# A change to a kernel

A Trainium2 kernel in raw Bass. Each change is traced through the code before it is run; then its result is given, and at the end why.

## The inputs

The reference program's inputs, by name, type and shape:

~~~text
L0_attn_hidden_states: float32 [4, 256, 512]
L0_attn_Wq: float32 [512, 512]
L0_attn_Wk: float32 [128, 512]
L0_attn_Wv: float32 [128, 512]
L0_attn_Wo: float32 [512, 512]
L0_ffn_w_gate: float32 [8, 170, 64]
L0_ffn_w_up: float32 [8, 170, 64]
L0_ffn_w_down: float32 [8, 64, 170]
L1_attn_Wq: float32 [512, 512]
L1_attn_Wk: float32 [512, 512]
L1_attn_Wv: float32 [512, 512]
L1_attn_Wo: float32 [512, 512]
L1_ffn_qweight: int32 [64, 512]
L1_ffn_qzeros: int32 [4, 64]
L1_ffn_scales: float16 [4, 512]
L1_ffn_g_idx: int32 [512]
L1_ffn_bias: float16 [512]
L2_attn_Wq: float32 [512, 512]
L2_attn_Wk: float32 [512, 128]
L2_attn_Wv: float32 [512, 128]
L2_attn_Wo: float32 [512, 512]
L2_ffn_w1: float32 [1792, 512]
L2_ffn_w1_scale: float32 [14, 4]
L2_ffn_w3: float32 [1792, 512]
L2_ffn_w3_scale: float32 [14, 4]
L2_ffn_w2: float32 [512, 1792]
L2_ffn_w2_scale: float32 [4, 14]
L3_attn_Wq: float32 [512, 512]
L3_attn_Wk: float32 [512, 128]
L3_attn_Wv: float32 [512, 128]
L3_attn_Wo: float32 [512, 512]
L3_ffn_U1: float32 [512, 128]
L3_ffn_V1: float32 [128, 2752]
L3_ffn_U2: float32 [1376, 128]
L3_ffn_V2: float32 [128, 512]
L3_ffn_b1: float32 [2752]
L3_ffn_b2: float32 [512]
~~~

## The kernel

This version passes the check below. Parts that the changes do not touch are left out, as marked.

~~~python
from contextlib import ExitStack
import concourse.bass as bass
import numpy as np
from concourse import mybir
F32 = mybir.dt.float32
F32R = mybir.dt.float32r
BF16 = mybir.dt.bfloat16
F16 = mybir.dt.float16
I32 = mybir.dt.int32
ALU = mybir.AluOpType
ACT = mybir.ActivationFunctionType
AX = mybir.AxisListType
P = 128
D = 512
KC = D // P
SEQS, SEQ = 4, 256
TILES = SEQS * SEQ // P
# ... lines 18 to 20 left out
UH = 16
GROUPS = UH // 4
# ... lines 23 to 25 left out
CAUSAL = [True, False, True, True]
ROPE = [True, False, True, True]
ROPE_BASE = {0: 10000.0, 2: 500000.0, 3: 10000.0}
EPS = 1e-5
SPLIT = 16
# ... lines 31 to 37 stand in the diff
HC2 = 14
HC3 = 11
INTER3 = 1376
# ... lines 41 to 46 left out
def octonion_table():
    s = np.zeros((8, 8, 8), np.float32)
# ... lines 49 to 95 left out
def unit(r, U):
    return 2 * r + U // UNITS, U % UNITS
def group(r, G):
    return 2 * r + G // (UNITS * GROUPS), G % (UNITS * GROUPS)
# ... lines 100 to 120 left out
        self.sem = ctx.enter_context(nc.semaphore(name))
        self.per_layer = per_layer
    def at(self, layer, n):
        return self.sem, sum(self.per_layer[:layer]) + n
class Banks:
    def __init__(self, nc, ctx):
        self.ps = ctx.enter_context(nc.psum_tensor("bank", [P, 8, 512], F32))
# ... lines 128 to 130 left out
        self.where = {}
        self.holder = [None] * 8
    def claim(self, key, bank, n=1):
        earlier = [self.emptied(k) for k in dict.fromkeys(self.holder[bank:bank + n]) if k is not None]
        self.where[key] = (bank, self.uses[bank], n)
# ... lines 136 to 138 left out
    def tensor(self, key):
        bank, _, n = self.where[key]
        return self.ps[:, bank, :] if n == 1 else self.ps[:, bank:bank + n, :]
    def filled(self, key):
        bank, use, _ = self.where[key]
        return self.full[bank], use + 1
    def emptied(self, key):
        bank, use, _ = self.where[key]
        return self.free[bank], use + 1
    def fills(self, key):
        return self.full[self.where[key][0]]
    def empties(self, key):
        return self.free[self.where[key][0]]
def program(nc, a, out):
    ctx = ExitStack()
    with ctx:
        def sem(name):
            return ctx.enter_context(nc.semaphore(name))
        base = 16512
        top = [base]
        names = {}
        def place(name, shape, dt, at=None):
            size = 2 if dt in (BF16, F16) else 4
            n = size
            for s in shape[1:]:
                n *= s
            n = (n + 31) // 32 * 32
            off = top[0] if at is None else at[0]
            t = nc.alloc_sbuf_tensor_at(name, shape, dt, offset=off)
            if at is None:
                top[0] += n
            else:
                at[0] += n
            names[name] = (off, n)
            return t
        def place_both(name, shape, at=None):
            whole = place(f"{name}_whole", shape, F32, at)
            return whole, nc.alloc_sbuf_tensor_at(name, shape, F32R, offset=names[f"{name}_whole"][0])
        x = place("x", [P, TILES, D], F32)
        gate = place("gate", [P, TILES, D], F32)
# ... lines 179 to 186 stand in the diff
        moments = place("moments", [P, TILES, 2], F32)
        vareps = place("vareps", [P, TILES], F32)
        minus_half = place("minus_half", [P, TILES], F32)
# ... lines 190 to 219 left out
        at = [WA]
        Wqkv1 = [place(f"Wqkv1_{hh}", [P, KC, 768], F32, at) for hh in range(2)]
        of_run = {}
        def attention_set(l, where, probs1):
            w = AttentionBuffers()
            kh = 4 if GQA[l] else UH
            w.kn = kh // 2
            w.vh = kh + 1 if GQA[l] else UH
            def put(kind, shape, dt, step=None, n=2):
                if (l // 2, kind, str(shape), dt) not in of_run:
                    at = [R + where[kind]]
# ... lines 231 to 256 left out
            w.negmaxT = put("negmaxT", [UH, SEQ], F32R)
            w.scaled = put("scaled", [P, SEQ // 32, 32], F32)
            w.recip = put("recip", [P, 2, SEQ // 32], F32, n=1)[0]
            return w
        first = {"qstack": WP - R, "kstack": WP - R + 8192, "rope_cos": WP - R + 10240, "rope_sin": WP - R + 12800,
                 "qT": 0, "kT": 8192, "qT_step": 16384, "kT_slots": UH // 2, "scaled": 32768, "pvT": 34816, "recip": 82560, "ring": 53248,
                 "pv": 65536, "V": 67712, "V_step": 2624, "V_heads": UH, "qk": 78208, "negmax": 82304,
                 "negmaxT": 82624, "probs": 84672}
        second = {"qT": 61440, "kT": 69632, "qT_step": -61440, "kT_slots": 2, "pv": 71680, "probs": 12288, "ring": 24576,
                  "qstack": 73728, "kstack": 81920, "rope_cos": 83968, "rope_sin": 86528, "qk": 89088,
                  "V": 91648, "V_step": 864, "V_heads": 5, "scaled": 95104, "pvT": 97152, "recip": 99456, "negmax": 99200, "negmaxT": 99520}
        after_first = 101056
        A = [attention_set(0, first, 0), attention_set(1, first, 0), attention_set(2, second, P), attention_set(3, second, P)]
        ctx_whole, ctx_lo, ctx_hi = [], [], []
        for r, where in enumerate((first, second)):
            at = [R + where["ring"]]
            whole, lo = place_both(f"ctxT{r}_lo", [P, RING, SEQ], at)
            ctx_whole.append(whole)
            ctx_lo.append(lo)
            ctx_hi.append(place(f"ctxT{r}_hi", [P, RING, SEQ], F32R, at))
# ... lines 277 to 287 left out
        for l, at_silu, at_h in ((0, hidden_from, [hidden_from + 4096 * (i + 1) for i in range(HBUFS[0])]),
                                 (2, WA, [WA + 4096, WA + 8192, R + second["ring"], R + second["ring"] + 4096]),
                                 (3, R + second["kstack"], [R + second["kstack"] + 4096, R + second["qstack"],
                                                            R + second["qstack"] + 4096, R + second["qT"],
                                                            R + second["qT"] + 4096])):
            silu[l], h_hi[l], h_whole[l], h_lo[l] = hidden_places(l, [at_silu], at_h)
        at = [R]
# ... lines 295 to 297 left out
        tscale = place("tscale", [P, 3], F32, at)
        tinv = place("tinv", [P, 3], F32, at)
        rounder = place("rounder", [P, 1], F32, at)
# ... lines 301 to 308 stand in the diff
                    for m in range(2)]
        at = [from_xT_lo]
        W1n = place("W1n", [P, KC, D], I32, at)
# ... lines 312 to 316 left out
        at = [from_xT_lo + 8192]
# ... lines 318 to 328 left out
        at = [from_zq]
        W1h = [place(f"W1h{i}", [P, D], F16, at) for i in range(2)]
        assert at[0] == from_xT_lo + 16384
        at = [R + after_first]
# ... lines 333 to 335 left out
        at = [names["ctxT0_hi"][0]]
        tanh1 = [place(f"tanh1_{i}", [P, D], F32, at) for i in range(2)]
        at = [R + 102496]
# ... lines 339 to 350 left out
        at = [WB]
# ... lines 352 to 362 left out
        at = [R + 10240]
        PT_lo.append(place("PT_lo1", [P, 512], F32R, at))
        at = [R]
# ... lines 366 to 369 left out
        at = [from_xT_hi]
# ... lines 371 to 373 left out
        at = [from_xT_lo]
        half3 = [place(f"half3_{i}", [P, 512], F32, at) for i in range(2)]
        splits3 = [("U1", slice(None)), ("U2", slice(None)), ("V2", slice(None)),
                   ("V1", slice(0, 4)), ("V1", slice(4, 8)), ("V1", slice(8, HC3))]
# ... lines 378 to 380 left out
        B = Banks(nc, ctx)
# ... lines 382 to 384 left out
        const_in = sem("constants_loaded")
# ... lines 386 to 392 left out
        w2_in = [sem(f"ffn2_chunk_loaded{i}") for i in range(W2BUFS)]
        m_rows = [sem(f"max_rows_placed{i}") for i in range(2)]
        out_done = sem("output_stored")
# ... lines 396 to 402 stand in the diff
        ln_rstd = mark("row_rstd", [SEQS] * 4)
        xn_ready = mark("rows_normalised", [TILES] * 4)
        xT_high = mark("xT_high", [TILES, 0, TILES, TILES])
# ... lines 406 to 439 left out
        ctx_low = mark("context_low", [4 * SEQS, 0, 4 * SEQS, 4 * SEQS])
        rope_part = mark("rope_parts", [32, 0, 32, 32])
        rope_done = mark("rope_done", [16, 0, 16, 16])
# ... lines 443 to 451 stand in the diff
            n, j = divmod(e, HIDDEN_CHUNKS[l])
            if j == HIDDEN_CHUNKS[l] - 1:
                return B.filled(("out", l, 4 * n + 3) if l != 3 else ("low2", n))
# ... lines 455 to 472 left out
        def _(pe):
            mm = nc.tensor.matmul
            passed = {}
            def claim(key, bank, n=1):
                ps, earlier = B.claim(key, bank, n)
                for emptied, value in earlier:
                    if passed.get(emptied, 0) < value:
                        pe.wait_ge(emptied, value)
                        passed[emptied] = value
# ... lines 482 to 493 left out
            def half_chunk(l, e, which, bank):
                n, j = divmod(e, HIDDEN_CHUNKS[l])
                tok = slice(n * 512, (n + 1) * 512)
                if which == 0:
                    if l == 0 and e == 0:
                        pe.wait_ge(*xT_high.at(0, 4))
                    elif l != 3 and j == 0:
                        for t in range(4 * n, 4 * n + 4):
                            pe.wait_ge(*B.emptied(("xT", l, t)))
# ... lines 503 to 508 left out
                    if l == 3 and j == 0:
                        pe.wait_ge(*B.emptied(("low", n)))
# ... lines 511 to 530 left out
                for c, (lh, rh) in enumerate(terms):
                    if l == 0 and e == 0 and which == 0 and c == KC:
                        for t in range(4):
                            pe.wait_ge(*B.emptied(("xT", 0, t)))
# ... lines 535 to 570 left out
            def weight_sum(m):
# ... lines 572 to 574 left out
                mm(ps[:, 0:1], ones[:], absum[:, m:m + 1], start=True, stop=True).then_inc(B.fills(key), 1)
            def low_rank_in(n):
                key = ("low", n)
                ps = claim(key, QKV_BANK)
                for t in range(4 * n, 4 * n + 4):
                    pe.wait_ge(*B.emptied(("xT", 3, t)))
# ... lines 581 to 587 left out
            def low_rank_out(n):
                if n == 0:
                    pe.wait_ge(*B.emptied(("low2", 0)))
# ... lines 591 to 593 left out
                for t in range(4 * n, 4 * n + 4):
                    tok = slice((t % 4) * P, (t % 4 + 1) * P)
# ... lines 596 to 599 left out
                    if t == 5:
                        pe.wait_ge(*B.emptied(("low2", 1)))
                    ps = B.tensor(key)
                    mm(ps[:], zh, W3_hi["V2"][:], start=False, stop=False)
                    mm(ps[:], zh, W3_lo["V2"][:], start=False, stop=False)
                    mm(ps[:], zl, W3_hi["V2"][:], start=False, stop=True).then_inc(B.fills(key), 1)
            def output_bias(t, bank):
# ... lines 607 to 609 left out
                mm(ps[:], ones_row[:], b2_hi[:], start=True, stop=False)
                mm(ps[:], ones_row[:], b2_lo[:], start=False, stop=False)
            def group_values(c):
                if c == 0:
                    pe.wait_ge(*deq.at(1, 12))
                for which, src in ((0, zf), (1, sf)):
                    key = ("group", c, which)
                    ps = claim(key, which)
                    mm(ps[:], onehot[:, c * P:(c + 1) * P], src[:], start=True, stop=True).then_inc(B.fills(key), 1)
            def tile1(t, bank):
# ... lines 620 to 625 left out
                for c in range(KC):
                    mm(ps[:], x1_hi[t % 2][:, c, :], W1[:, c, :], start=(c == 0), stop=False)
                    mm(ps[:], x1_lo[t % 2][:, c, :], W1[:, c, :], start=False, stop=False)
                mm(ps[:], ones16[:], bias1[:], start=False, stop=True).then_inc(B.fills(key), 1)
            def project(l, u, tau, bank, between=None):
                t, hh = 2 * (u // 2) + tau, u % 2
                if u < 2 and tau == 0:
                    if GQA[l]:
                        pe.wait_ge(*wqkv_low.at(l, 2 * u + 2))
# ... lines 635 to 641 stand in the diff
                    ps = claim(key, bank + (key[0] == "v"))
                    terms = []
                    for c in range(KC):
                        tok = slice(t * P, (t + 1) * P)
# ... lines 646 to 651 left out
                    for c, (lh, rh) in enumerate(terms):
                        if between is not None and c == len(terms) // 2:
                            between()
                        ins = mm(ps[:, 0:width], lh, rh, start=(c == 0), stop=(c == len(terms) - 1))
                    ins.then_inc(B.fills(key), 1)
            def turn_stacks(l, u, half):
                turn_queries(l, u, half, QKV_BANK)
                turn_keys(l, u, half, *KEYS_BANKS[GQA[l]])
            def turn_queries(l, u, half, bank):
                for tau in range(2):
                    i = 2 * u + tau
                    pe.wait_ge(*pads.at(l, PADS[l]))
                    pe.wait_ge(*stack_hi.at(l, HI * (i + 1)))
                    pe.wait_ge(*stack_lo.at(l, 2 * (i + 1)))
                    key = ("qT", l, u, tau, half)
                    ps = claim(key, bank + tau)
                    for p in range(4):
                        ins = nc.tensor.transpose(ps[:, p * P:(p + 1) * P].bitcast(F32R),
                                                  A[l].qstack[tau][:, 8 * half + 2 * p:8 * half + 2 * p + 2, :]
                                                  .rearrange("p h s -> p (h s)"), ident_r[:])
                    ins.then_inc(B.fills(key), 1)
            def turn_keys(l, u, half, bank, banks=1):
                n = A[l].kn // 2
                key = ("kT", l, u, half)
# ... lines 676 to 679 left out
                for tau in range(2):
                    for p in range(n):
                        ins = nc.tensor.transpose(ps[:, tau, p * P:(p + 1) * P].bitcast(F32R),
                                                  A[l].kstack[tau][:, n * half + p, :, :].rearrange("p h s -> p (h s)"),
                                                  ident_r[:])
                ins.then_inc(B.fills(key), 1)
            def scores_rows(r, G, qb, banks=None):
                l, gi = group(r, G)
                u, g = divmod(gi, GROUPS)
                if g % 2 == 0 and qb == 0:
                    for tau in range(2):
                        pe.wait_ge(*B.emptied(("qT", l, u, tau, g // 2)))
                    pe.wait_ge(*B.emptied(("kT", l, u, g // 2)))
                nk = (qb + 1) * P if CAUSAL[l] else SEQ
                key = ("S", l, u, g, qb)
                ps = claim(key, *(banks or ROWS[qb]))
                for pl in range(2):
                    for par in range(2):
                        half = slice(64 * par, 64 * par + 64)
                        ins = mm(ps[:, par, pl * nk:(pl + 1) * nk], A[l].qT[u % 2][half, 2 * g + pl, qb * P:(qb + 1) * P],
                                 A[l].kT[u % 2][half, key_slot(l, g, pl), 0:nk], start=(pl == 0),
                                 stop=(pl == 1 and not CAUSAL[l]))
                if CAUSAL[l]:
# ... lines 703 to 711 stand in the diff
                ps = claim(key, MAX_BANK[GQA[l]] if bank is None else bank)
                pe.wait_ge(*B.emptied(("S", l, u, GROUPS - 1, 1)))
                for qb in range(2):
                    ins = nc.tensor.transpose(ps[0:UH, qb * P:(qb + 1) * P], A[l].negmax[u % 2][:, qb, :], ident[:])
                ins.then_inc(B.fills(key), 1)
            def scores_cols(l, u, g, kb):
                if g == 0 and kb == 1:
                    pe.wait_ge(m_rows[u % 2], 32 * (4 * l + u // 2 + 1))
                q0 = kb * P if CAUSAL[l] else 0
                nq = SEQ - q0
                key = ("ST", l, u, g, kb)
                if not GQA[l] and kb == 1:
                    halves = [claim(key + (par,), COLS[kb][0] + par) for par in range(2)]
                    for pl in range(2):
                        for par in range(2):
                            r = slice(64 * par, 64 * par + 64)
                            ins = mm(halves[par][:, pl * nq:(pl + 1) * nq], A[l].kT[u % 2][r, key_slot(l, g, pl), kb * P:(kb + 1) * P],
                                     A[l].qT[u % 2][r, 2 * g + pl, q0:SEQ], start=True, stop=True)
                            if pl == 1:
                                ins.then_inc(B.fills(key + (par,)), 1)
                    return
                ps = claim(key, *COLS[kb])
                for pairs in ((0, 2),) if GQA[l] else ((0, 1), (1, 2)):
                    n = pairs[1] - pairs[0]
                    for par in range(2):
# ... lines 737 to 753 stand in the diff
                    q0 = kb * P if CAUSAL[l] else 0
                    for i in range(4):
                        kv = 2 * (i // 2) + g // 2 if GQA[l] else 8 * (i // 2) + 2 * g + i % 2
                        ins = mm(ps[32 * i:32 * i + 32, q0:SEQ], A[l].Vflat[u % 4][:, (kb * A[l].vh + kv) * CELL:(kb * A[l].vh + kv) * CELL + 32],
                                 A[l].probs[gi % 2][kb][:, i, q0 - kb * A[l].probs1:],
                                 start=(kb == 0), stop=(kb == 1))
                ins.then_inc(B.fills(key), 1)
            def project_out(l, b, tau, bank):
# ... lines 762 to 770 left out
                for c in range(KC):
                    n = (2 * UNITS * (l % 2) + 4 * b + c) % RING
                    tok = slice(tau * P, (tau + 1) * P)
# ... lines 774 to 779 left out
                for c, (lh, rh) in enumerate(terms):
                    ins = mm(ps[:], lh, rh, start=(c == 0), stop=(c == len(terms) - 1))
                ins.then_inc(B.fills(key), 1)
            def slot(r, G):
                U, g = divmod(G, GROUPS)
                l, u = unit(r, U)
# ... lines 786 to 791 left out
                if g == 0 and U + 1 < RUN:
                    turn_stacks(*unit(r, U + 1), 1)
                    filled_out = True
                if g == 2 and U + 2 < RUN:
                    turn_stacks(*unit(r, U + 2), 0)
# ... lines 797 to 954 left out
        def _(act):
# ... lines 956 to 986 left out
            def gate_silu(l, e):
# ... lines 988 to 990 left out
                if e >= 2:
                    act.wait_ge(*B.emptied(("up", l) + divmod(e - 2, HIDDEN_CHUNKS[l])))
# ... lines 993 to 1004 left out
            def hidden_high(l, e):
                act.wait_ge(*B.emptied(("up", l) + divmod(e, HIDDEN_CHUNKS[l])))
                nc.scalar.activation(h_hi[l][e % HBUFS[l]][:], h_whole[l][e % HBUFS[l]][:], copy).then_inc(h_high.sem, 1)
            def gate_tanh(l, e):
# ... lines 1009 to 1011 left out
                if e >= 2:
                    act.wait_ge(*B.emptied(("up", l) + divmod(e - 2, HIDDEN_CHUNKS[l])))
# ... lines 1014 to 1021 left out
            def out_tile(l, t):
# ... lines 1023 to 1025 left out
                if l == 1:
                    if t >= 2:
                        act.wait_ge(*B.emptied(("out", l, t - 2)))
                    nc.scalar.activation(tanh1[t % 2][:], B.tensor(key), ACT.Tanh, scale=0.5).then_inc(tanh_done.sem, 1)
                    return
                if l == 3:
                    dst = silu3[t % 2][:]
                    if t >= 2:
                        act.wait_ge(*gated.at(l, t - 1))
                else:
                    dst = gate[:, t, :]
                nc.scalar.activation(dst, B.tensor(key), ACT.Silu, **kw).then_inc(B.empties(key), 1)
# ... lines 1038 to 1040 left out
            def split_tile1(t):
# ... lines 1042 to 1045 left out
                act.wait_ge(*B.emptied(("xT", 1, t)))
# ... lines 1047 to 1057 left out
            def low_rank_high(key, dst):
                act.wait_ge(*B.filled(key))
                nc.scalar.activation(dst, B.tensor(key), copy).then_inc(pz_high.sem, 1)
# ... lines 1061 to 1180 left out
            def stack_high(l, u, tau):
# ... lines 1182 to 1185 left out
                else:
                    act.wait_ge(*B.emptied(("qkv", l, u, tau)))
                    src = A[l].qk[i % 2]
                qs = A[l].qstack[tau][:]
                ks = A[l].kstack[tau][:].rearrange("p n h s -> p (n h) s")
                n = 2 * A[l].kn
                if earlier(l, u):
                    act.wait_ge(*B.filled(("kT", *earlier(l, u), 1)))
                    act.wait_ge(*B.filled(("qT", *earlier(l, u), 1, 1)))
                dst = qs[:, :, 0:48].rearrange("p h (s d) -> p h s d", d=SPLIT)[:, :, 0:3:2, :]
                nc.scalar.activation(dst, src[:, 0:UH, :].unsqueeze(2).to_broadcast([P, UH, 2, HD]), copy).then_inc(stack_hi.sem, 1)
                nc.scalar.activation(ks[:, :, 0:32].rearrange("p n (s d) -> p n s d", d=SPLIT),
                                     src[:, UH:UH + n, :].unsqueeze(2).to_broadcast([P, n, 2, HD]), copy).then_inc(stack_hi.sem, 1)
# ... lines 1199 to 1210 left out
            def exponentials(r, G, kb):
                l, gi = group(r, G)
                u, g = divmod(gi, GROUPS)
                if G >= 2:
                    act.wait_ge(*B.filled(("PV", *group(r, G - 2))))
                q0 = kb * P if CAUSAL[l] else 0
                nq = SEQ - q0
                key = ("ST", l, u, g, kb)
                if not GQA[l] and kb == 1:
                    for par in range(2):
                        half = key + (par,)
                        act.wait_ge(*B.filled(half))
                        nc.scalar.activation(A[l].probs[gi % 2][kb][:, 2 * par:2 * par + 2, :],
                                             B.tensor(half).rearrange("p (h q) -> p h q", h=2),
                                             ACT.Exp, scale=0.25).then_inc(B.empties(half), 1)
# ... lines 1226 to 1230 left out
            def take_pv(r, G):
                l, gi = group(r, G)
# ... lines 1233 to 1237 left out
                nc.scalar.activation(A[l].pv[:, gi % 2, :], B.tensor(key)[:, 0:SEQ], copy).then_inc(B.empties(key), 1)
# ... lines 1239 to 1292 left out
            nc.scalar.activation(ident_r[:], ident[:], copy).then_inc(mask_set.sem, 1)
# ... lines 1294 to 1306 left out
        def _(dve):
# ... lines 1308 to 1331 left out
            def scale_rows(l, b):
                dve.wait_ge(*ln_rstd.at(l, b + 1))
                for t in (2 * b, 2 * b + 1):
                    dst, src = xn[t][:], x[:, t, :]
                    if l == 1:
                        dst = xn[t][:].rearrange("p (s r) -> p r s", s=8)
# ... lines 1338 to 1340 left out
            def weight_mean(m):
# ... lines 1342 to 1346 left out
                dve.wait_ge(*B.emptied(key))
# ... lines 1348 to 1364 left out
            def ternary(i0, i1):
# ... lines 1366 to 1368 left out
                for m, k in pieces0[i0:i1]:
# ... lines 1370 to 1376 left out
                    for c in range(KC):
                        j = 2 * (c ^ k)
                        dst = W0[m][:, c, 2 * k * WIDTH0:(2 * k + 2) * WIDTH0].rearrange("p (k o) -> p k o", k=2)
# ... lines 1380 to 1405 left out
            def dequantise(c):
                kz, ks = ("group", c, 0), ("group", c, 1)
# ... lines 1408 to 1410 left out
                dve.wait_ge(*B.emptied(kz))
                dve.wait_ge(*B.filled(ks))
                if c >= 2:
                    dve.wait_ge(*deq_done.at(1, c - 1))
                v.tensor_tensor(W1h[c % 2][:], W1f[:, c, :], B.tensor(ks)[:], ALU.mult).then_inc(B.empties(ks), 1)
                dve.wait_ge(*B.emptied(ks))
# ... lines 1417 to 1428 left out
            def hidden(l, e):
                n, j = divmod(e, HIDDEN_CHUNKS[l])
                key = ("up", l, n, j)
                dve.wait_ge(*B.emptied(("gate", l, n, j)))
# ... lines 1433 to 1447 left out
            def hidden_tanh(l, e):
# ... lines 1449 to 1452 left out
                if l == 2:
                    v.scalar_tensor_tensor(t, t, 1.0, B.tensor(gk), ALU.add, ALU.mult).then_inc(B.empties(gk), 1)
                    dve.wait_ge(*B.emptied(gk))
                else:
                    dve.wait_ge(*B.emptied(gk))
# ... lines 1458 to 1475 left out
            def low_rank_low(i, key, high, dst):
                dve.wait_ge(*pz_high.at(3, i + 1))
                v.tensor_tensor(dst, B.tensor(key), high.bitcast(F32), ALU.subtract).then_inc(B.empties(key), 1)
# ... lines 1479 to 1482 left out
            def gate_rows(l, t):
                dve.wait_ge(*B.emptied(("O", l, t // 2, t % 2)))
                dve.wait_ge(*B.emptied(("out", l, t)))
# ... lines 1486 to 1492 left out
            def ffn0():
# ... lines 1494 to 1496 left out
                for e in range(2 * HC0):
# ... lines 1498 to 1500 left out
                    if e + 2 in LATE_ROWS:
                        row_statistics(0, LATE_ROWS[e + 2][0] // 2)
                    if e + 1 in LATE_ROWS:
# ... lines 1504 to 1511 stand in the diff
                    for t in LATE_ROWS.get(e, ()):
                        transposed_low(0, t)
                    if HC0 < e <= HC0 + 4:
# ... lines 1515 to 1522 left out
                for half in range(2):
                    take_key_stacks(0, 0, half)
# ... lines 1525 to 1612 left out
            def rope(l, u, tau):
                i = 2 * u + tau
                dve.wait_ge(*B.emptied(("qkv", l, u, tau)))
# ... lines 1616 to 1630 left out
            def row_max(r, G, qb):
                l, gi = group(r, G)
                u, g = divmod(gi, GROUPS)
                nk = (qb + 1) * P if CAUSAL[l] else SEQ
# ... lines 1635 to 1639 left out
            def take_key_stacks(l, u, half):
                key = ("kT", l, u, half)
                dve.wait_ge(*B.filled(key))
                if GQA[l]:
                    v.tensor_copy(A[l].kT[u % 2][:, A[l].key_step * half, :], B.tensor(key)[:, 0:SEQ]).then_inc(B.empties(key), 1)
                else:
                    n = A[l].kn // 2
                    dst = A[l].kT[u % 2][:, n * half:n * half + n, :]
                    v.tensor_copy(dst.rearrange("p s (t q) -> p t s q", t=2),
                                  B.tensor(key).rearrange("p t (s q) -> p t s q", s=n)).then_inc(B.empties(key), 1)
            def take_max(l, u):
                key = ("mT", l, u)
                dve.wait_ge(*B.filled(key))
                v.tensor_copy(A[l].negmaxT[u % 2][:], B.tensor(key)[0:UH, 0:SEQ]).then_inc(B.empties(key), 1)
            def turn_values(r, q):
                l, qi = pair(r, q)
                for gi in (2 * qi, 2 * qi + 1):
                    dve.wait_ge(*B.emptied(("PV", l, gi)))
# ... lines 1658 to 1671 left out
            def residual(l, b, tau):
# ... lines 1673 to 1675 left out
                dve.wait_ge(*B.emptied(("out", l, t)))
# ... lines 1677 to 1681 left out
                if l == 1 and b == SEQS - 1:
                    dve.wait_ge(*B.emptied(key))
# ... lines 1684 to 1761 left out
        def _(pool):
            gp = nc.gpsimd
            def inverse_deviation(l, b):
                pool.wait_ge(*ln_var.at(l, b + 1))
                gp.tensor_tensor(rstd[:, 2 * b:2 * b + 2], vareps[:, 2 * b:2 * b + 2], minus_half[:, 0:2],
                                 ALU.pow).then_inc(ln_rstd.sem, 1)
            def add_rows(l, b, tau):
                t = 2 * b + tau
                pool.wait_ge(*B.emptied(("O", l, b, tau)))
                gp.tensor_tensor(x[:, t, :], x[:, t, :], gate[:, t, :], ALU.add).then_inc(x_done.sem, 1)
            def weights_low(l, i):
                pool.wait_ge(*w_high.at(l, i + 1))
                if l == 2:
                    for k in range(0, 3 * KC, KC):
                        hi, whole, lo = (W[i % W2BUFS][:, k:k + KC, :] for W in (W2_hi, W2_whole, W2_lo))
                        ins = gp.tensor_tensor(lo, whole, hi.bitcast(F32), ALU.subtract)
                else:
                    hi, whole, lo = (part3(W, i) for W in (W3_hi, W3_whole, W3_lo))
                    ins = gp.tensor_tensor(lo, whole, hi.bitcast(F32), ALU.subtract)
                ins.then_inc(w_low.sem, 1)
            def hidden_low(e):
                pool.wait_ge(*h_high.at(3, e + 1))
                gp.tensor_tensor(h_lo[3][e % HBUFS[3]][:], h_whole[3][e % HBUFS[3]][:], h_hi[3][e % HBUFS[3]][:].bitcast(F32),
                                 ALU.subtract).then_inc(h_low.sem, 1)
            def wo_low_part(l, c):
                hi, whole, lo = wo_piece(l, c)
                pool.wait_ge(*wo_high.at(l, c + 1))
                gp.tensor_tensor(lo, whole, hi.bitcast(F32), ALU.subtract).then_inc(wo_low.sem, 1)
            def wqkv_low_part(l, p):
                hi, whole, lo = wqkv_piece(l, p)
                pool.wait_ge(*wqkv_high.at(l, p + 1))
# ... lines 1793 to 1803 stand in the diff
                    gp.memset(A[l + 1].V[i][:, :, :, HD + 1:CELL], 0.0).then_inc(pads.sem, 1)
                    gp.memset(A[l].V[i][:, :, 4, 0:HD], 0.0).then_inc(pads.sem, 1)
                    if not GQA[l + 1]:
                        gp.memset(A[l + 1].Vflat[i][:, 2 * A[l + 1].vh * CELL:], 0.0).then_inc(pads.sem, 1)
            def scale_context(r, q):
# ... lines 1809 to 1813 left out
                gp.tensor_tensor(A[l].scaled[q % 2][:].rearrange("p b (g d) -> p g b d", g=2), A[l].pvT[:, :, :, 0:HD],
                                 A[l].recip[:].unsqueeze(3).to_broadcast([P, 2, SEQ // 32, HD]),
                                 ALU.mult).then_inc(ctx_scaled.sem, 1)
            def context_low(r, q):
                l, qi = pair(r, q)
                if GQA[l]:
                    pool.wait_ge(*ctx_high.at(l, qi + 1))
                    gp.tensor_tensor(ctx_lo[r][:, q % RING, :], ctx_whole[r][:, q % RING, :],
                                     ctx_hi[r][:, q % RING, :].bitcast(F32), ALU.subtract).then_inc(ctx_low.sem, 1)
            def stack_low(l, u, tau):
# ... lines 1824 to 1826 left out
                qs, ks = A[l].qstack[i % 2], A[l].kstack[i % 2]
                gp.tensor_tensor(qs[:, :, 16:32], src[:, 0:UH, :], qs[:].bitcast(F32)[:, :, 0:16],
                                 ALU.subtract).then_inc(stack_lo.sem, 1)
                n = 2 * A[l].kn
# ... lines 1831 to 1850 stand in the diff
                    pool.wait_ge(*B.filled(("kT", 0, UNITS - 1, 1)))
                    set_key_pads(1)
                if g < 2 and U + 2 < RUN:
                    stack_low(*unit(r, U + 2), g)
# ... lines 1855 to 1893 left out
            def ffn3():
                for e in range(CHUNKS3_EARLY, 2 * HC3):
# ... lines 1896 to 1901 left out
                    if e == CHUNKS3_EARLY + 2:
                        context_low(1, RUN * GROUPS // 2 - 1)
                        pool.wait_ge(*bias_set.at(3, 1))
                        gp.memset(ones_row[:].bitcast(F32), 1.0).then_inc(bias_set.sem, 1)
                        gp.tensor_tensor(b2_lo[:], b2_whole[:], b2_hi[:].bitcast(F32), ALU.subtract).then_inc(bias_set.sem, 1)
            pool.wait_ge(*ones_set.at(0, 3))
            for b in range(2):
                inverse_deviation(0, b)
            for m in range(2):
                gp.memset(W0[m][:, :, HID0:].bitcast(F32), 0.0).then_inc(padding_set.sem, 1)
# ... lines 1912 to 1917 stand in the diff
                    stack_low(0, u, tau)
            for G in range(RUN * GROUPS):
                slot(0, G)
# ... lines 1921 to 1925 left out
        def _(sp):
            xv = a["x"].rearrange("(t p) d -> p t d", p=P)
            def load(dst, src, s):
                sp.dma_start(dst, src).then_inc(s, 16)
# ... lines 1930 to 1934 left out
            load(sign_in[:], a["sign_in"], signs_in)
            load(sign_hid[:], a["sign_hid"], signs_in)
            for b in range(2, SEQS):
# ... lines 1938 to 1944 stand in the diff
            assert n == CONSTS
            def load_chunk(e):
                if e >= W2BUFS:
                    sp.wait_ge(*chunk_used(2, e - W2BUFS))
                load(W2_whole[e % W2BUFS][:], a["w123"][:, e % HC2], w2_in[e % W2BUFS])
            def place_maxima(r, U):
                l, u = unit(r, U)
                sp.wait_ge(*B.emptied(("mT", l, u)))
                for par in range(2):
                    row = 64 * par + STACK
                    load(A[l].qT[u % 2][row:row + 1, :, :].bitcast(F32), A[l].negmaxT[u % 2][8 * par:8 * par + 8, :].bitcast(F32),
                         m_rows[u % 2])
            def loads_0(U):
# ... lines 1958 to 1960 left out
                if U == 5:
                    for dst, name in [(W1q, "qweight"), (zq, "qzeros"), (sh, "scales"), (gidx, "g_idx"), (four, "four")]:
                        load(dst[:], a[name], ffn1_in)
# ... lines 1964 to 1971 left out
                if U == 15:
                    sp.wait_ge(*B.filled(("ST", 1, UNITS - 2, GROUPS - 1, 0)))
                    load_chunk(2)
            def loads_1(U):
# ... lines 1976 to 1979 left out
                if U == 6:
                    sp.wait_ge(*B.filled(("qkv", 2, UNITS - 1, 1)))
                    for dst, name in [(W3_whole[n], n) for n in ("U1", "U2", "V2")] + [(b1, "b1")]:
                        load(dst[:], a[name], ffn3_in[0])
# ... lines 1984 to 1989 left out
            def slot(r, G):
                U, g = divmod(G, GROUPS)
# ... lines 1992 to 1998 left out
                if r == 0 and (U, g) == (15, 3):
                    sp.wait_ge(*B.filled(("ST", 1, UNITS - 1, GROUPS - 1, 0)))
# ... lines 2001 to 2022 left out
            sp.wait_ge(*B.filled(("ST", 3, UNITS - 1, GROUPS - 1, 0)))
            load(b2_whole[:], a["b2"], ffn3_in[2])
            ov = out.rearrange("(t p) d -> p t d", p=P)
            for t in range(TILES):
                sp.wait_ge(*x_done.at(LAYERS - 1, t + 1))
                sp.dma_start(ov[:, t:t + 1, :], x[:, t:t + 1, :]).then_inc(out_done, 16)
            sp.wait_ge(out_done, 16 * TILES)
CONSTS = 8
LOADS1 = 5
LOADS3 = {0: 4, 1: 1}
def layouts(inputs):
    g = {k: np.asarray(v) for k, v in inputs.items()}
    o = {"x": g["L0_attn_hidden_states"].reshape(SEQS * SEQ, D)}
# ... lines 2036 to 2050 stand in the diff
    hid = np.minimum(np.arange(HC0 * P) // 170, 7)
    o["sign_hid"] = np.ascontiguousarray(sign[hid].reshape(HC0, P, OCT).transpose(1, 0, 2))
    for l in (0, 2, 3):
        inv = (1.0 / np.float32(ROPE_BASE[l]) ** (np.arange(0, HD, 2, dtype=np.float32) / HD)).astype(np.float32)
        ang = (np.arange(SEQ, dtype=np.float32)[:, None] * inv[None, :]).astype(np.float32)
        c, s = np.cos(ang), np.sin(ang)
        o[f"cos{l}"] = np.ascontiguousarray(np.concatenate([c, c], 1).reshape(2, P, HD).transpose(1, 0, 2)).astype(np.float32)
        o[f"sin{l}"] = np.ascontiguousarray(np.concatenate([-s, s], 1).reshape(2, P, HD).transpose(1, 0, 2)).astype(np.float32)
    shift_order = np.arange(D).reshape(64, 8).T.reshape(-1)
    halves = np.concatenate([np.arange(0, HD, 2), np.arange(1, HD, 2)])
    for l in range(LAYERS):
# ... lines 2062 to 2066 left out
        of_pairs = [8 * (j % 2) + j // 2 for j in range(UH)]
        q = wq.reshape(D, 2, UH, HD)[:, :, of_pairs]
        k = wk.reshape(D, 2, -1, HD)[:, :, [0, 2, 1, 3] if GQA[l] else of_pairs]
        wo = wo.reshape(2, UH, HD, D)[:, [8 * (j % 8 // 4) + 2 * (2 * (j // 8) + j % 2) + j // 2 % 2 for j in range(UH)]].reshape(D, D)
# ... lines 2071 to 2073 left out
        w = np.concatenate([y.reshape(D, 2, -1) for y in (q, k, v)], axis=2)
        o[f"Wqkv{l}"] = np.ascontiguousarray(w.reshape(KC, P, 2, -1).transpose(1, 0, 2, 3))
        o[f"Wo{l}"] = np.ascontiguousarray(wo.reshape(KC, P, D).transpose(1, 0, 2))
    assert (which == np.arange(OCT)[:, None] ^ np.arange(OCT)[None, :]).all()
    for name, key in (("Wg0", "w_gate"), ("Wu0", "w_up")):
        w = g[f"L0_ffn_{key}"].transpose(2, 0, 1)
        o[name] = np.ascontiguousarray(np.concatenate([w, w[:, np.arange(OCT) ^ 1]]))
    w = g["L0_ffn_w_down"][which].transpose(0, 3, 1, 2).reshape(HID0, D)
    pad = np.zeros((HC0 * P, D), np.float32)
# ... lines 2083 to 2085 left out
    o["qweight"] = np.concatenate([qw, qw])
# ... lines 2087 to 2089 left out
    o["four"] = np.arange(4, dtype=np.float32).reshape(4, 1)
# ... lines 2091 to 2127 left out
~~~

## The check

Each version is built for the chip and then run in the instruction-level simulator with its race detector on. The run must end, and the outputs must be finite and agree with the reference within bounds. A version can fail by a data race, a semaphore race, a deadlock, NaN or inf, wrong values, a read of memory that it has not written, or a refusal by the build. The simulator fills memory that was never written with NaN and refuses most reads of bytes that still belong to an earlier tile.

## Change 1, to the kernel above

~~~diff
--- before.py
+++ after.py
@@ -31,7 +31,7 @@
 STACK = 3 * SPLIT
 CELL = HD + 4
 RING = 6
-NEG = -1.0e30
+NEG = -2.0 ** 100
 ROUND = 1.5 * 2.0 ** 23
 WIDTH0 = 1366 // 8
 HID0, HC0 = 8 * WIDTH0, 11
@@ -179,8 +179,8 @@
         xn = [nc.alloc_sbuf_tensor_at(f"xn{i}", [P, D], F32, offset=names["gate"][0] + i * D * 4) for i in range(TILES)]
         ident = place("ident", [P, P], F32)
         ident_r = place("ident_r", [P, P], F32R)
-        cut_rows = place("cut_rows", [P, 2, P], BF16)
-        cut_keys = place("cut_keys", [P, 2, 2, 64], BF16)
+        cuts = place("cuts", [P, 5, 64], BF16)
+        half_marks = place("half_marks", [P, 2], F32)
         cosT = {l: place(f"cos{l}", [P, 2, HD], F32) for l in (0, 2, 3)}
         sinT = {l: place(f"sin{l}", [P, 2, HD], F32) for l in (0, 2, 3)}
         stats = place("stats", [P, TILES, 6], F32)
@@ -301,8 +301,7 @@
         assert at[0] <= R + first["V"] and R + first["negmax"] <= hidden_from
         at = [WP]
         ones = place("ones", [P, P], F32, at)
-        cut_rows_f = place("cut_rows_f", [P, 2, P], F32, at)
-        cut_keys_f = place("cut_keys_f", [P, 2, 2, 64], F32, at)
+        cuts_f = place("cuts_f", [P, 5, 64], F32, at)
         sign_in = place("sign_in", [P, KC, OCT], F32, at)
         sign_hid = place("sign_hid", [P, HC0, OCT], F32, at)
         compact0 = [nc.alloc_sbuf_tensor_at(f"compact{m}", [P, OCT, WIDTH0], F32, offset=WA + m * QKV_BYTES // 2)
@@ -396,7 +395,7 @@
         def mark(name, per_layer):
             return Mark(nc, ctx, name, per_layer)
         ones_set = mark("ones_set", [3, 0, 0, 0])
-        mask_set = mark("mask_set", [3, 0, 0, 0])
+        mask_set = mark("mask_set", [2, 0, 0, 0])
         ln_stat = mark("row_stats", [TILES] * 4)
         ln_mom = mark("row_moments", [TILES] * 4)
         ln_var = mark("row_variance", [SEQS] * 4)
@@ -443,9 +442,8 @@
         HI = 2
         stack_hi = mark("stack_hi", [16 * HI] * 4)
         stack_lo = mark("stack_lo", [32] * 4)
-        PADS = [6 + 4 * 4, 4, 6 + 3 * 4, 0]
+        PADS = [6 + 7 + 4 * 4, 4, 6 + 7 + 3 * 4, 0]
         pads = mark("pads_set", PADS)
-        causal_cut = mark("causal_cut", [64, 0, 64, 64])
         rs_ready = mark("reciprocal_ready", [4 * SEQS] * 4)
         x_done = mark("x_updated", [TILES] * 4)
         def chunk_used(l, e):
@@ -635,7 +633,7 @@
                     else:
                         pe.wait_ge(qkv_in[l][u], 16)
                 if u == 0 and tau == 0:
-                    pe.wait_ge(*mask_set.at(0, 3))
+                    pe.wait_ge(*mask_set.at(0, 2))
                 pe.wait_ge(*B.emptied(("xT", l, t)))
                 for key, c0, width in ([(("qkv", l, u, tau), 0, 384)] if GQA[l] else
                                        [(("qkv", l, u, tau), 0, 512), (("v", l, u, tau), 512, 256)]):
@@ -703,9 +701,9 @@
                     for j in range(2):
                         for par in range(2):
                             half = slice(64 * par, 64 * par + 64)
+                            dst = ps[64 * j:64 * j + 64, par, 0:2 * nk].rearrange("p (h k) -> p h k", h=2)
                             k0 = nk - P + 64 * j
-                            dst = ps[:, par, 0:2 * nk].rearrange("p (h k) -> p h k", h=2)[:, :, k0:k0 + 64]
-                            ins = mm(dst, cut_rows[half, j, :], cut_keys[half, j, :, :], start=False, stop=(j == 1))
+                            ins = mm(dst[:, :, k0:k0 + 64], cuts[half, 0, :], cuts[half, 1:3, :], start=False, stop=True)
                 ins.then_inc(B.fills(key), 1)
             def turn_max(l, u, bank=None):
                 key = ("mT", l, u)
@@ -737,17 +735,20 @@
                         r = slice(64 * par, 64 * par + 64)
                         ins = mm(ps[:, par, pairs[0] * nq:pairs[1] * nq].rearrange("p (h q) -> p h q", h=n),
                                  A[l].kT[u % 2][r, key_slot(l, g, pairs[0]), kb * P:(kb + 1) * P],
-                                 A[l].qT[u % 2][r, 2 * g + pairs[0]:2 * g + pairs[1], q0:SEQ], start=True, stop=True)
+                                 A[l].qT[u % 2][r, 2 * g + pairs[0]:2 * g + pairs[1], q0:SEQ], start=True, stop=not CAUSAL[l])
+                if CAUSAL[l]:
+                    for j in range(2):
+                        for par in range(2):
+                            r = slice(64 * par, 64 * par + 64)
+                            dst = ps[64 * j:64 * j + 64, par, 0:2 * nq].rearrange("p (h q) -> p h q", h=2)
+                            ins = mm(dst[:, :, 64 * j:64 * j + 64], cuts[r, 0, :], cuts[r, 3:5, :], start=False, stop=True)
                 ins.then_inc(B.fills(key), 1)
             def weigh_values(r, G, slot):
                 l, gi = group(r, G)
                 u, g = divmod(gi, GROUPS)
                 key = ("PV", l, gi)
                 ps = claim(key, values_bank(*divmod(slot, GROUPS)))
-                if CAUSAL[l]:
-                    pe.wait_ge(*causal_cut.at(l, 2 * (gi + 1)))
-                else:
-                    pe.wait_ge(*B.emptied(("ST", l, u, g, 0)))
+                pe.wait_ge(*B.emptied(("ST", l, u, g, 0)))
                 for tau in range(2):
                     pe.wait_ge(*B.emptied(("qkv" if GQA[l] else "v", l, u, tau)))
                 for kb in range(2):
@@ -1504,8 +1505,7 @@
                         scale_rows(0, LATE_ROWS[e + 1][0] // 2)
                     if e == 2:
                         dve.wait_ge(const_in, 16 * CONSTS)
-                        v.tensor_copy(cut_rows[:], cut_rows_f[:]).then_inc(mask_set.sem, 1)
-                        v.tensor_copy(cut_keys[:], cut_keys_f[:]).then_inc(mask_set.sem, 1)
+                        v.tensor_copy(cuts[:], cuts_f[:]).then_inc(mask_set.sem, 1)
                     if e + 2 < HC0 + LAG[0]:
                         ternary(after_step[e + 1], after_step[e + 2])
                     hidden(0, e)
@@ -1793,11 +1793,24 @@
                 gp.tensor_tensor(lo, whole, hi.bitcast(F32), ALU.subtract).then_inc(wqkv_low.sem, 1)
             def set_key_pads(l):
                 for i in range(2):
-                    gp.memset(A[l].kstack[i][:, :, :, STACK:STACK + 1].bitcast(F32), 1.0).then_inc(pads.sem, 1)
-                    gp.memset(A[l].kstack[i][:, :, :, STACK + 1:64].bitcast(F32), 0.0).then_inc(pads.sem, 1)
+                    kr = A[l].kstack[i][:].rearrange("p n h s -> p (n h) s")
+                    ks = kr.bitcast(F32)
+                    gp.memset(ks[:, :, STACK:STACK + 1], 1.0).then_inc(pads.sem, 1)
+                    c = STACK + 1
+                    if CAUSAL[l]:
+                        if i == 1:
+                            gp.memset(ks[:, :, c:c + 1], 0.0).then_inc(pads.sem, 1)
+                        c += i
+                        gp.tensor_copy(kr[:, :, c], half_marks[:, 1:2].to_broadcast([P, 2 * A[l].kn])).then_inc(pads.sem, 1)
+                        c += 1
+                    gp.memset(ks[:, :, c:64], 0.0).then_inc(pads.sem, 1)
             def set_pads(l):
                 for i in range(2):
-                    gp.memset(A[l].qstack[i][:, :, STACK:64].bitcast(F32), 0.0).then_inc(pads.sem, 1)
+                    qs = A[l].qstack[i][:].bitcast(F32)
+                    c = STACK + 1 + i
+                    gp.memset(qs[:, :, STACK:c], 0.0).then_inc(pads.sem, 1)
+                    gp.tensor_copy(A[l].qstack[i][:, :, c], half_marks[:, 0:1].to_broadcast([P, UH])).then_inc(pads.sem, 1)
+                    gp.memset(qs[:, :, c + 1:64], 0.0).then_inc(pads.sem, 1)
                 set_key_pads(l)
                 for i in range(4):
                     gp.memset(A[l + 1].V[i][:, :, :, HD:HD + 1], 1.0).then_inc(pads.sem, 1)
@@ -1831,20 +1844,8 @@
                 ks = ks[:].rearrange("p n h s -> p (n h) s")
                 gp.tensor_tensor(ks[:, :, 32:48], src[:, UH:UH + n, :], ks.bitcast(F32)[:, :, 0:16],
                                  ALU.subtract).then_inc(stack_lo.sem, 1)
-            def cut_future(r, G):
-                l, gi = group(r, G)
-                u, g = divmod(gi, GROUPS)
-                for kb in (1, 0):
-                    pool.wait_ge(*B.emptied(("ST", l, u, g, kb)))
-                    q0 = kb * (P - A[l].probs1)
-                    blk = A[l].probs[gi % 2][kb][:, :, q0:q0 + P]
-                    gp.affine_select(out=blk, in_=blk, compare_op=ALU.is_ge, fill=0.0, base=0,
-                                     pattern=[[0, 4], [1, P]], channel_multiplier=-1).then_inc(causal_cut.sem, 1)
             def slot(r, G):
                 U, g = divmod(G, GROUPS)
-                l, u = unit(r, U)
-                if CAUSAL[l]:
-                    cut_future(r, G)
                 if pair_turned(G - 1) is not None:
                     context_low(r, pair_turned(G - 1))
                 if r == 0 and (U, g) == (6, 0):
@@ -1912,6 +1913,7 @@
             for b in range(2, SEQS):
                 inverse_deviation(0, b)
             pool.wait_ge(*B.filled(("up", 0, 1, 4)))
+            pool.wait_ge(const_in, 16 * CONSTS)
             set_pads(0)
             for u in range(2):
                 for tau in range(2):
@@ -1938,7 +1940,7 @@
                 load(x[:, 2 * b:2 * b + 2, :], xv[:, 2 * b:2 * b + 2, :], x_in[b])
             load(W0_whole[2][:], a["Wd0"], ffn_in[2])
             n = 0
-            for dst, name in [(cut_rows_f, "cut_rows"), (cut_keys_f, "cut_keys")] + [(cosT[l], f"cos{l}") for l in (0, 2, 3)] + \
+            for dst, name in [(cuts_f, "cuts"), (half_marks, "half_marks")] + [(cosT[l], f"cos{l}") for l in (0, 2, 3)] + \
                     [(sinT[l], f"sin{l}") for l in (0, 2, 3)]:
                 load(dst[:], a[name], const_in)
                 n += 1
@@ -2036,15 +2038,13 @@
     eye = np.eye(P, dtype=np.float32)
     o["ident"] = eye
     r = np.arange(64)
-    rows = np.zeros((64, 2, P), np.float32)
-    rows[r, 0, r] = 1
-    rows[r[:63], 1, 64 + r[:63]] = 1
-    rows[63, 1, 0:64] = 1
-    keys = np.zeros((64, 2, 2, 64), np.float32)
-    keys[:] = np.where(r[None, :] > r[:, None], np.float32(NEG), np.float32(0))[:, None, None, :]
-    keys[63, 1] = NEG
-    o["cut_rows"] = np.concatenate([rows, rows])
-    o["cut_keys"] = np.concatenate([keys, keys])
+    cuts = np.zeros((64, 5, 64), np.float32)
+    cuts[r, 0, r] = 1
+    cuts[:, 1:3] = np.where(r[None, :] > r[:, None], np.float32(NEG), np.float32(0))[:, None, :]
+    cuts[:, 3:5] = np.where(r[None, :] < r[:, None], np.float32(NEG), np.float32(0))[:, None, :]
+    second = np.arange(P) >= 64
+    o["half_marks"] = np.stack([np.where(second, 0.0, 1.0), np.where(second, NEG, 0.0)], 1).astype(np.float32)
+    o["cuts"] = np.concatenate([cuts, cuts])
     which, sign = octonion_table()
     i_of = np.arange(D) // 64
     o["sign_in"] = np.ascontiguousarray(sign[i_of].reshape(KC, P, OCT).transpose(1, 0, 2))
~~~

### Trace

1. The diff, in order.
- `NEG` becomes -2^100.
- `cut_rows`/`cut_keys` (512 + 512 B) become `cuts` [P,5,64] BF16 (640 B) and `half_marks` [P,2] F32 (8 B, padded to 32).
- At `WP` the two float stagings (2048 B) become `cuts_f` (1280 B), so `sign_in` and `sign_hid` move down.
- `mask_set` goes from 3 to 2 and `PADS` gains 7 for layers 0 and 2. `causal_cut` goes, and `project` waits for 2.
- `scores_rows` adds its cut on 64 partitions at a time. `scores_cols` gains a cut in PSUM.
- `weigh_values` waits for `("ST", l, u, g, 0)` emptied.
- DVE makes one copy, not two.
- `set_key_pads` and `set_pads` write mark columns on Pool.
- `cut_future` goes, with `l, u` in Pool's `slot`. Pool waits on `const_in`.
- SP loads the new constants, and `layouts` builds them.

2. Counts. `mask_set`: the DVE copy gives 1 and ACT's `ident_r` copy gives 1, so 2. `const_in`: `cuts_f`, `half_marks`, three cos and three sin make 8 = `CONSTS`, so Pool's `16 * CONSTS` is the full total of that semaphore. Pads for l=0: query side 3 per buffer, 6; key side 3 for i=0 and 4 for i=1, 7; V loop 4 × 4 = 16. The sum is 29 = `6 + 7 + 4 * 4`. For l=2 the V loop gives 3 each: 25, as listed. `set_key_pads(1)` gives two memsets per buffer, 4. All agree.

3. Which layers are causal and grouped? `scores_cols` returns early for `not GQA[l] and kb == 1`, with no cut. If layer 0 were ungrouped, its lower-right triangle would stay open. The `GQA` list is not printed. However, `context_low` increments only `if GQA[l]`, and its mark has counts `[4 * SEQS, 0, 4 * SEQS, 4 * SEQS]`; `set_pads(0)` zeroes cell 4 of `A[0].V`, the extra cell of `w.vh = kh + 1 if GQA[l]`; and the 16 of `PADS[0]` needs `not GQA[1]`. Hence GQA is [True, False, True, True], equal to `CAUSAL`. The early return serves layer 1 alone, which has no mask.

4. Is the mask complete in columns form? For kb=0, nq=256 and the main matmul fills `ps[:, par, 0:512]`, one 2 KiB bank. The cut for j=0 goes to partitions 0-63, queries 0-63; j=1 to partitions 64-127, queries 64-127. The product of the identity `cuts[r, 0, :]` with `cuts[r, 3:5, :]` places NEG at key row m, query column c where c < m. For kb=1, q0=128 and nq=128, with the same two triangles. What remains is late keys against early queries in one tile. Tile i has query column 49+i equal to 1 on its first 64 rows and key column 49+i equal to NEG on its last 64, so the product is NEG exactly there.

5. Can marks leak across tiles? Query tile 1: `qs[:, :, STACK:c]` with c=50 zeroes 48 and 49; 50 is the mark; 51 to 63 are zero. Key tile 0: 48 is 1, 49 the mark, 50 to 63 zero. Their pad product is 0 apart from the maximum's row 48. Key tile 1: 49 is zero, 50 the mark. Allowed scores are untouched. Layer 1 may inherit the query marks in shared `qstack`, but its key columns 49 to 63 are memset to 0, so they contribute zero.

6. Rows form. qb=0: nk=128, k0 is 0 then 64. qb=1: nk=256, k0 is 128 then 192. `cuts[:, 1:3]` holds NEG where key > query, right for both. Cross blocks come from the marks. Row maxima therefore see allowed keys only, and every row keeps its diagonal.

7. Do the smaller cut matmuls break accumulation? Each is K=64 at rows 64·par, M=64 at columns 64·j, rhs [64,2,64], dst [64,2,64]. None sets `start`, and the main matmul has set the bits, so they add. The Trainium skill's PSUM page keeps the bits per quadrant and column: j=0 covers quadrants 0 and 1, j=1 covers 2 and 3, and neither clears. Different row tiles of one tiling mode may not write the same bank and quadrant at once; par selects both row tile and bank, so they do not. The count sits on the last matmul; the TensorE page has matmuls complete in program order, so it covers all four.

8. Values. 1 and 2^100 are powers of two, exact in bf16 and unharmed by float32r rounding. Transposing by the identity gives NEG plus zeros. Masked scores are about -2^100, scaled by 0.25 and exponentiated to 0; no infinity arises.

9. New Pool writes. `gp.tensor_copy(kr[:, :, c], half_marks...)` has shapes [P,4] and [P,4], on the query side [P,16]; both operands are in SBUF. Float32r output on Pool already appears in `stack_low`. `half_marks` is written by DMA in the permanent area and read after the added `const_in` wait. Columns 48 to 63 are written once each and are disjoint from `stack_high` (0:48 and 0:32) and `stack_low` (16:32 and 32:48). PE waits for `pads.at(l, PADS[l])` before query turns, and these precede the key turns in `turn_stacks`.

10. Overlay at `WP`. `A[0].qstack` starts there, over `ones`, `cuts_f`, `sign_in` and `sign_hid`, now 512 + 1280 + 128 + 352 = 2272 B, formerly 3040, inside the first 4096 B buffer either way. Could the pads overwrite `cuts_f` before DVE reads it at e=2? `set_pads(0)` follows `B.filled(("up", 0, 1, 4))`, chunk 15. Its PSUM bank must have been emptied by later DVE work, which follows the copy on a strict FIFO. `cuts` itself is covered for PE by the `mask_set` wait of 2.

11. The removed Pool pass. Before, `causal_cut` implied both halves of ST emptied; now only kb=0 is awaited. Is `probs[..][1]` written by then? The removed loop `for kb in (1, 0)` and the `m_rows` wait at `kb == 1` both point to kb=1 being exponentiated first. ACT is strict FIFO, so kb=0's count would cover kb=1; layer 1 relies on that order already. The ACT slot calling it is left out. The reverse hazard, ACT rewriting probs, is held by `B.filled(("PV", *group(r, G - 2)))`.

12. Pool's lost pacing. Those waits existed only in causal layers; layer 1, just before the buffer change to run 1, had none. `stack_low` reads `stack_high`'s output, and that function waits for the earlier `kT` and `qT` turns; `context_low`, `weights_low` and `wqkv_low_part` wait on their own marks. `scale_context`'s waits, and whether the rest of `slot` uses `l` or `u`, are left out and not guessed.

13. Weighing. Counts, mask geometry, PSUM flags and lifetimes close on printed lines. The riskiest new access is PE reading `probs[gi % 2][1]` on the kb=0 count, closed by ACT's order; next is Pool reading `half_marks`, closed by `pool.wait_ge(const_in, 16 * CONSTS)`. The forecast is a pass, with residual doubt over unseen Pool waits.

Verdict before the run: it passes the check (chance of passing: 82 in 100).

### Result

The version passed the check. It also gave the right result on a Trainium2 chip.

## Why change 1 passed

A near version failed with a data race:

~~~text
RaceCondition: Serialization hazard (Pool instruction with Q7 core 4 writing SBUF partitions 64-79 then Pool instruction with Q7 core 0 writing SBUF partitions 64-79): the earlier instruction is Pool instruction #12 and engine Pool is only synchronized with Pool instructions through #11 when the current instruction issues; two Q7 cores both reading, or both writing, the same 16 SBUF partitions at the same time can corrupt data and hang the Pool engine (seen on trn2 hardware). Make the Pool engine wait for the earlier instruction's completion before it issues the current one.
Earlier instruction:
[cut]
~~~

From that version to this one (the hunks that bear on the fault; 6 others are left out):

~~~diff
--- before.py
+++ after.py
@@ -1793,15 +1794,15 @@
             def set_key_pads(l):
                 for i in range(2):
-                    ks = A[l].kstack[i][:].bitcast(F32)
-                    gp.memset(ks[:, :, :, STACK:STACK + 1], 1.0).then_inc(pads.sem, 1)
+                    kr = A[l].kstack[i][:].rearrange("p n h s -> p (n h) s")
+                    ks = kr.bitcast(F32)
+                    gp.memset(ks[:, :, STACK:STACK + 1], 1.0).then_inc(pads.sem, 1)
                     c = STACK + 1
                     if CAUSAL[l]:
                         if i == 1:
-                            gp.memset(ks[:, :, :, c:c + 1], 0.0).then_inc(pads.sem, 1)
+                            gp.memset(ks[:, :, c:c + 1], 0.0).then_inc(pads.sem, 1)
                         c += i
-                        gp.memset(ks[0:64, :, :, c:c + 1], 0.0).then_inc(pads.sem, 1)
-                        gp.memset(ks[64:P, :, :, c:c + 1], NEG).then_inc(pads.sem, 1)
+                        gp.tensor_copy(kr[:, :, c], half_marks[:, 1:2].to_broadcast([P, 2 * A[l].kn])).then_inc(pads.sem, 1)
                         c += 1
-                    gp.memset(ks[:, :, :, c:64], 0.0).then_inc(pads.sem, 1)
+                    gp.memset(ks[:, :, c:64], 0.0).then_inc(pads.sem, 1)
             def set_pads(l):
                 for i in range(2):
@@ -1809,6 +1810,5 @@
                     c = STACK + 1 + i
                     gp.memset(qs[:, :, STACK:c], 0.0).then_inc(pads.sem, 1)
-                    gp.memset(qs[0:64, :, c:c + 1], 1.0).then_inc(pads.sem, 1)
-                    gp.memset(qs[64:P, :, c:c + 1], 0.0).then_inc(pads.sem, 1)
+                    gp.tensor_copy(A[l].qstack[i][:, :, c], half_marks[:, 0:1].to_broadcast([P, UH])).then_inc(pads.sem, 1)
                     gp.memset(qs[:, :, c + 1:64], 0.0).then_inc(pads.sem, 1)
                 set_key_pads(l)
~~~

The change could most easily have broken in Pool's pad writes, where each mark column needs one value on partitions 0-63 and another on 64-127. The version writes each with a single Pool instruction from partition 0, such as `gp.tensor_copy(A[l].qstack[i][:, :, c], half_marks[:, 0:1].to_broadcast([P, UH]))`. Cores are counted from the operand's start partition. All pad memsets and copies in these lines start at 0, so core k meets the same 16 partitions each time.

The near version split the column: `gp.memset(qs[0:64, ...])`, then `gp.memset(qs[64:P, ...])`, and likewise `ks[64:P, ...]`. With start 64, core 0 writes 64-79, which core 4 writes in an instruction from 0 over all partitions. That is the message's pair. Likely the earlier is `gp.memset(qs[:, :, STACK:c], 0.0)` and the later `qs[64:P, ...]`; the message does not name them. The columns are disjoint, but the hazard goes by partitions.

The deciding rule comes from the message: two cores both writing the same 16 partitions need a wait for completion. The GPSIMD page agrees that consecutive Pool instructions are no barrier between cores. The values move into `half_marks`, and `pool.wait_ge(const_in, 16 * CONSTS)` orders that DMA before the read.

The trace in hindsight. The forecast was right. Step 9 came nearest: it checked shapes, memories and disjoint columns of the new Pool writes, but not the operands' start partitions, so the near version's hazard was never asked about. Step 13's "lifetimes close on printed lines" is false: step 11's order of the two `kb` calls lies in an ACT slot left out.

Step 10's bank reuse behind chunk 15, step 11's order and parts of step 12 rest on left-out lines or inference. The recounted 29, 25, 8, 2272 and 3040 hold. The pass settles these doubts for the simulated run, among them the `probs` read on the kb=0 count. The correct chip run adds no proof of order.

To carry over. When a Pool fill is split by partition range, compare the start partitions of neighbouring Pool instructions: a different start can give the same 16 partitions to another Q7 core, so disjoint columns do not suffice without a completion wait.
